# A change to a kernel

A Trainium2 kernel in raw Bass. Each change is traced through the code before it is run; then its result is given, and at the end why.

## The inputs

From the reference program:

~~~python
kernel_name = 'mk_gnn_preln_d2_gnn_r8_b7bef5'
~~~

The reference program's inputs, by name, type and shape:

~~~text
x: float32 [12500, 32]
src: int32 [200000]
dst: int32 [200000]
edge_attr_16: float32 [200000, 16]
L0_gnn_w1a: float32 [48, 96]
L0_gnn_b1a: float32 [96]
L0_gnn_w1b: float32 [96, 96]
L0_gnn_b1b: float32 [96]
L0_gnn_w2a: float32 [128, 48]
L0_gnn_b2a: float32 [48]
L0_gnn_w2b: float32 [48, 32]
L0_gnn_b2b: float32 [32]
~~~

## The kernel

This version passes the check below. Parts that the changes do not touch are left out, as marked.

~~~python
from contextlib import ExitStack
import concourse.bass as bass
from concourse import mybir
FP32 = mybir.dt.float32
BF16 = mybir.dt.bfloat16
FP16 = mybir.dt.float16
FP8 = mybir.dt.float8e3
U8 = mybir.dt.uint8
I32 = mybir.dt.int32
ALU = mybir.AluOpType
ACT = mybir.ActivationFunctionType
AX = mybir.AxisListType
P = 128
N = 12500
E = 200000
DN = 32
DE = 16
DI = DN + DE
DH = 2 * DI
STEPS = 10
ALPHA = 0.1
EPS = 1e-5
J = -(-N // P)
NP = P * J
NL = N - P * (J - 1)
G = 16
T = 1568
# ... lines 28 to 31 left out
ROUND = 12582912.0
ZB = 7
ZJ = J // ZB
ZW = ZJ * DN
SLOTS = 2
WD = 4
WBITS = 2
WINDOWS = NP // WD
WG = P // WD
WC = WD * J
TD = T + SLOTS * G
assert P == 1 << BITS and WD == 1 << WBITS and T == J * G and WC <= 512 and T % G == 0 and NP > N and EP >= E and J % ZB == 0 and ZW <= 512
def per_node(tile, d=DN):
    return tile.rearrange("p (j d) -> p j d", d=d)
def spread_over(column, d=DN):
    return column.unsqueeze(2).broadcast_to([P, J, d])
def row_vector(v):
    return v.rearrange("(a d) -> a d", a=1)
class Dram:
    def __init__(self, nc):
        dram = lambda name, shape, dt=FP32: nc.dram_tensor(name, shape, dt).ap()
        self.table = dram("row_table", (NP, DN))
        self.attrs = dram("attrs_padded", (EP, DE))
        self.keys = dram("edge_keys", (EP, 2))
        self.starts = dram("window_starts", (1, WINDOWS), I32)
        self.running = dram("running_sums", (P, TD, DH))
        self.counts = dram("edge_counts", (J + SLOTS, P, J, P), U8)
class Kept:
    def __init__(self, nc, ctx, dram, tag):
        self.tag, self.dram = tag, dram
        sb = lambda name, shape, dt=FP32: ctx.enter_context(nc.sbuf_tensor(f"{name}_{tag}", shape, dt))
        self.banks = ctx.enter_context(nc.psum_tensor(f"banks_{tag}", [P, 8, 512], FP32))
# ... lines 64 to 66 left out
        self.in_deg = sb("in_deg", [P, J])
        self.in_cap = sb("in_cap", [P, J])
        self.in_inv = sb("in_inv", [P, J])
        self.src_norm = sb("src_norm", [P, J])
        self.dst_norm = sb("dst_norm", [P, J])
        self.iota = sb("iota_row", [P, P])
        self.iota16 = sb("iota_row16", [P, P], BF16)
        self.ident = sb("identity", [P, P])
        self.zeros = sb("zeros", [P, 512])
        self.zeros16 = sb("zeros16", [P, P], BF16)
        self.w1a = sb("w1a_b1a", [P, DH])
# ... lines 78 to 82 left out
class Edges:
    def __init__(self, nc, ctx, tag):
        sb = lambda name, shape, dt=FP32: ctx.enter_context(nc.sbuf_tensor(f"{name}_{tag}", shape, dt))
        self.src = sb("src_ends", [P, T], I32)
        self.dst = sb("dst_ends", [P, T], I32)
        self.src_part = sb("src_part", [P, T])
        self.src_place = sb("src_place", [P, T])
        self.dst_part = sb("dst_part", [P, T])
        self.dst_place = sb("dst_place", [P, T])
def setup(nc, b, edges, ins):
    with ExitStack() as ctx:
        sem = lambda name: ctx.enter_context(nc.semaphore(f"{name}_{b.tag}"))
        sb = lambda name, shape, dt=FP32: ctx.enter_context(nc.sbuf_tensor(f"{name}_{b.tag}", shape, dt))
        filled, loaded, attrs_copied, iotas, ident_made, split = (
            sem("filled"), sem("loaded"), sem("attrs_copied"), sem("iotas"), sem("ident_made"), sem("split"))
        zero_rows = sb("zero_rows", [P, (EP - E) * DE // 64])
        iota_i = sb("iota_int", [P, P], I32)
        low, high = sb("end_low", [P, T], I32), sb("end_high", [P, T], I32)
        block = ctx.enter_context(nc.Block())
# ... lines 102 to 111 left out
            for tile, ends in ((edges.src, ins["src"]), (edges.dst, ins["dst"])):
# ... lines 113 to 127 left out
        def _(pool):
            nc.gpsimd.iota(iota_i[:, :], pattern=[[1, P]], base=0, channel_multiplier=0).then_inc(iotas, 1)
            nc.gpsimd.memset(b.ident[:, :], 0.0).then_inc(ident_made, 1)
            pool.wait_ge(ident_made, 1)
            nc.gpsimd.affine_select(out=b.ident[:, :], in_=b.ident[:, :], compare_op=ALU.not_equal, fill=1.0,
                                    base=0, pattern=[[-1, P]], channel_multiplier=1).then_inc(ident_made, 1)
            pool.wait_ge(ident_made, 2)
# ... lines 135 to 176 left out
        block = ctx.enter_context(nc.Block())
# ... lines 178 to 199 left out
        def _(act):
            act.wait_ge(done, 6)
            nc.scalar.sqrt(mean[:, :], var[:, :]).then_inc(rooted, 1)
def store_table(nc, b, tile):
    tag = b.tag
    with nc.semaphore(f"table_stored_{tag}") as stored, nc.Block() as block:
        @block.sync
        def _(sp):
            sp.dma_start(b.dram.table.rearrange("(p j) d -> p (j d)", j=J), tile[:, :]).then_inc(stored, 16)
            sp.wait_ge(stored, 16)
def degrees(nc, b, edges):
    with ExitStack() as ctx:
        sem = lambda name: ctx.enter_context(nc.semaphore(f"{name}_{b.tag}"))
        sb = lambda name, shape, dt=FP32: ctx.enter_context(nc.sbuf_tensor(f"{name}_{b.tag}", shape, dt))
        hot, used, summed, normed = sem("hot_made"), sem("hot_used"), sem("deg_summed"), sem("deg_normed")
        rooted = sem("deg_rooted")
        term, out_cap = sb("deg_newton", [P, J]), sb("out_cap", [P, J])
        part_hot = sb("part_hot", [P, 2, 2, G // 2, P], BF16)
        place_hot = sb("place_hot", [P, 2, 2, G // 2, J], BF16)
        count = b.banks
        block = ctx.enter_context(nc.Block())
# ... lines 221 to 243 left out
        def _(act):
            act.wait_ge(normed, 3)
            nc.scalar.sqrt(b.src_norm[:, :], out_cap[:, :]).then_inc(rooted, 1)
            nc.scalar.sqrt(b.dst_norm[:, :], b.in_cap[:, :]).then_inc(rooted, 1)
# ... lines 248 to 263 left out
def edge_sums(nc, b, edges, agg_tile, messages, s, tiles, third=None):
    idx, rows, turn, msg, part_hot, spread, w_third = tiles
    sums, work = b.banks, b.banks[:, ZB, :]
    sums_to = per_node(agg_tile[:, :], DH + 1) if messages else per_node(b.f[:, :])
    with nc.Block() as block:
# ... lines 269 to 272 left out
                pool.sem_inc(s["taken"], 1)
# ... lines 274 to 279 left out
            pool.inc_swdge_sem([s["gathered"]], [T * 16], mode="sub")
        if messages:
            @block.sync
            def _(sp):
                attrs = b.dram.attrs.rearrange("(p t) d -> p t d", t=T)
                with sp.Fori(0, T // G) as i:
                    sp.wait_ge(s["idx_ready"], i + 1)
                    sp.sem_inc(s["taken"], 1)
                    sp.dma_start(rows[:, :, DN:DI], attrs[:, bass.ds(i * G, G), :]).then_inc(s["attrs"], 16)
                    sp.wait_ge(s["attrs"], (i + 1) * 16)
                    sp.sem_inc(s["attrs_ready"], 1)
            @block.scalar
            def _(act):
                with act.Fori(0, T // G) as i:
                    for c in range(0, G, 2):
                        act.wait_ge(s["turned"], i * (G // 2) + c // 2 + 1)
                        nc.scalar.copy(turn[:, :], work[:, 0:P]).then_inc(s["turn_read"], 1)
# ... lines 297 to 302 left out
                nc.vector.tensor_copy(w_third[:, :], b.w1a[:, bass.ds(third * DN, DN)]).then_inc(s["ones"], 1)
# ... lines 304 to 312 left out
                        nc.vector.tensor_scalar(msg[:, r, :], work[:, 256:256 + DN], 0.0, None, ALU.max).then_inc(s["mix_read"], 1)
# ... lines 314 to 326 left out
                nc.vector.tensor_copy(to, sums[:, z, 0:ZW].rearrange("p (j d) -> p j d", d=DN)).then_inc(s["copied"], 1)
            dve.wait_ge(s["copied"], ZB)
        @block.tensor
        def _(pe):
# ... lines 331 to 335 left out
            pe.sem_inc(s["mix_read"], 1)
# ... lines 337 to 356 left out
            for z in range(ZB):
                last = zero(z, start=False, stop=True)
            last.then_inc(s["summed"], 1)
def node_mlp(nc, b, agg_tile):
    B = 2
    with ExitStack() as ctx:
        tag = b.tag
        sem = lambda name: ctx.enter_context(nc.semaphore(f"mlp_{name}_{tag}"))
        staged, turned, turn_read, agg_mixed, agg_read, hidden, hidden_read, out_made, out_added, filled = (
# ... lines 366 to 368 left out
        h_in = ctx.enter_context(nc.sbuf_tensor(f"h_in_{tag}", [P, B, DN], FP32))
# ... lines 370 to 372 left out
        mid = ctx.enter_context(nc.sbuf_tensor(f"mid_{tag}", [P, B * P], FP32))
        block = ctx.enter_context(nc.Block())
        ps = b.banks
        agg = per_node(agg_tile[:, :], DH + 1)
        h = per_node(b.h[:, :])
        @block.vector
        def _(dve):
# ... lines 380 to 384 left out
            with dve.Fori(0, J // B) as i:
                at = bass.ds(i * B, B)
# ... lines 387 to 398 left out
        def _(act):
            act.wait_ge(filled, 2)
            with act.Fori(0, J // B) as i:
                act.wait_ge(agg_mixed, i + 1)
                nc.scalar.copy(mix[:, :], ps[0:DH, 1, 0:B * P]).then_inc(agg_read, 1)
                act.wait_ge(hidden, i + 1)
                nc.scalar.activation(mid[0:DI, :], ps[0:DI, 2, 0:B * P], ACT.Relu, bias=b.b2a[:, :]).then_inc(hidden_read, 1)
        @block.tensor
        def _(pe):
            with pe.Fori(0, J // B) as i:
                pe.wait_ge(staged, 2 * i + 2)
                for c in range(B):
                    nc.tensor.transpose(ps[0:DH + 1, 0, c * P:(c + 1) * P], agg_in[:, c, :], b.ident[:, :])
                    last = nc.tensor.transpose(ps[0:DN, 4, c * P:(c + 1) * P], h_in[:, c, :], b.ident[:, :])
                last.then_inc(turned, 1)
                pe.wait_ge(turn_read, 2 * i + 2)
                nc.tensor.matmul(ps[0:DH, 1, 0:B * P], b.w1b[:, :], agg_t[:, :], start=True, stop=True).then_inc(agg_mixed, 1)
                pe.wait_ge(agg_read, i + 1)
                nc.tensor.matmul(ps[0:DI, 2, 0:B * P], b.w2a_h[:, :], h_t[:, :], start=True, stop=False)
                nc.tensor.matmul(ps[0:DI, 2, 0:B * P], b.w2a_agg[:, :], mix[:, :], start=False, stop=True).then_inc(hidden, 1)
                pe.wait_ge(hidden_read, i + 1)
                for c in range(B):
                    last = nc.tensor.matmul(ps[:, 3, c * DN:(c + 1) * DN], mid[0:65, c * P:(c + 1) * P], b.w2b[0:65, :],
                                            start=True, stop=True)
                last.then_inc(out_made, 1)
                pe.wait_ge(out_added, i + 1)
GATHER_SEMS = ("idx_ready", "taken", "rows_ready", "attrs", "attrs_ready", "turned", "turn_read", "ones", "mixed", "mix_read", "used", "hot",
               "summed", "copied", "scaled", "stored")
def general_layers(nc, b, edges, agg_tile):
    with ExitStack() as ctx:
        s = {name: ctx.enter_context(nc.semaphore(f"any_{name}")) for name in GATHER_SEMS}
        low, high = s["idx_ready"].num, s["stored"].num
        assert high - low == len(GATHER_SEMS) - 1
        s["gathered"] = ctx.enter_context(nc.semaphore("any_gathered"))
        sb = lambda name, shape, dt=FP32: ctx.enter_context(nc.sbuf_tensor(f"any_{name}", shape, dt))
        tiles = (sb("idx", [P, G], I32), sb("rows", [P, G, 64]), sb("turn", [P, P]), sb("msg", [P, 2, DN]),
                 sb("part_hot", [P, 2, P]), sb("spread", [P, 2, J * DN]), sb("w_third", [P, DN]))
        spread = tiles[5]
        def start_again():
            nc.gpsimd.sem_clear(range(low, high + 1))
            nc.all_engine_barrier()
        layer_norm_relu(nc, b, "in")
        store_table(nc, b, b.h)
        with nc.Fori(0, DH // DN) as third:
            edge_sums(nc, b, edges, agg_tile, True, s, tiles, third)
            start_again()
        node_mlp(nc, b, agg_tile)
        layer_norm_relu(nc, b, "mid")
        with nc.Block() as block:
            @block.vector
            def _(dve):
                nc.vector.tensor_copy(b.f[:, :], b.h[:, :]).then_inc(s["scaled"], 1)
                dve.wait_ge(s["scaled"], 1)
        start_again()
        with nc.Fori(0, STEPS) as step:
            with nc.Block() as block:
                @block.vector
                def _(dve):
                    nc.vector.tensor_tensor(per_node(spread[:, 0, :]), per_node(b.f[:, :]), spread_over(b.src_norm[:, :]),
                                            ALU.mult).then_inc(s["scaled"], 1)
                @block.sync
                def _(sp):
                    sp.wait_ge(s["scaled"], 1)
                    sp.dma_start(b.dram.table.rearrange("(p j) d -> p (j d)", j=J), spread[:, 0, :]).then_inc(s["stored"], 16)
                    sp.wait_ge(s["stored"], 16)
            start_again()
            edge_sums(nc, b, edges, agg_tile, False, s, tiles)
            start_again()
            with nc.Block() as block:
                @block.vector
                def _(dve):
                    combine(nc, dve, b, s["scaled"])
            start_again()
def combine(nc, dve, b, scaled):
    nc.vector.tensor_tensor(per_node(b.f[:, :]), per_node(b.f[:, :]), spread_over(b.dst_norm[:, :]), ALU.mult).then_inc(scaled, 1)
    dve.wait_ge(scaled, 1)
    nc.vector.tensor_scalar(b.f[:, :], b.f[:, :], 1.0 - ALPHA, None, ALU.mult).then_inc(scaled, 1)
    dve.wait_ge(scaled, 2)
    nc.vector.scalar_tensor_tensor(out=b.f[:, :], in0=b.h[:, :], scalar=ALPHA, in1=b.f[:, :], op0=ALU.mult,
                                   op1=ALU.add).then_inc(scaled, 1)
    dve.wait_ge(scaled, 3)
def store_result(nc, b, out):
    with nc.semaphore(f"result_added_{b.tag}") as added, nc.semaphore(f"result_stored_{b.tag}") as stored, nc.Block() as block:
        @block.vector
        def _(dve):
            nc.vector.tensor_tensor(b.f[:, :], b.f[:, :], b.x[:, :], ALU.add).then_inc(added, 1)
        @block.sync
        def _(sp):
            sp.wait_ge(added, 1)
# ... lines 488 to 493 stand in the diff
        edges = Edges(nc, ctx, "any")
        agg_tile = ctx.enter_context(nc.sbuf_tensor("agg_nodes_any", [P, J * (DH + 1)], FP32))
        setup(nc, b, edges, ins)
# ... lines 497 to 504 stand in the diff
    import numpy as np
    import concourse.bacc as bacc
    from concourse.bass_utils import run_bass_kernel_spmd
    nc = bacc.Bacc("TRN2", target_bir_lowering=False, num_devices=1)
    arrays, ins = {}, {}
    for name in INPUTS:
        a = np.ascontiguousarray(inputs[name])
        arrays[f"in_{name}"] = a
        ins[name] = nc.dram_tensor(f"in_{name}", a.shape, mybir.dt.from_np(a.dtype), kind="ExternalInput").ap()
    out = nc.dram_tensor("out_nodes", (N, DN), FP32, kind="ExternalOutput").ap()
    program(nc, ins, out)
    result = run_bass_kernel_spmd(nc, [arrays], core_ids=[0])
    return result.results[0]["out_nodes"]
~~~

## The check

Each version is built for the chip and then run in the instruction-level simulator with its race detector on. The run must end, and the outputs must be finite and agree with the reference within bounds. A version can fail by a data race, a semaphore race, a deadlock, NaN or inf, wrong values, a read of memory that it has not written, or a refusal by the build. The simulator fills memory that was never written with NaN and refuses most reads of bytes that still belong to an earlier tile.

## Change 1, to the kernel above

~~~diff
--- before.py
+++ after.py
@@ -488,6 +488,555 @@
             sp.dma_start(out[0:P * (J - 1), :].rearrange("(j p) d -> p j d", p=P), per_node(b.f[:, :])[:, 0:J - 1, :]).then_inc(stored, 16)
             sp.dma_start(out[P * (J - 1):N, :], b.f[0:NL, (J - 1) * DN:J * DN]).then_inc(stored, 16)
             sp.wait_ge(stored, 32)
+def prepare_sorted(nc, b, edges, ins, kept):
+    same, cont, last_row, unsorted = kept
+    with ExitStack() as ctx:
+        sem = lambda name: ctx.enter_context(nc.semaphore(f"{name}_{b.tag}"))
+        sb = lambda name, shape, dt=FP32: ctx.enter_context(nc.sbuf_tensor(f"{name}_{b.tag}", shape, dt))
+        made, keyed, first_in, summed, counted, moved, starts_out, starts_in, tri = (
+            sem("prep_made"), sem("keys_made"), sem("next_first_in"), sem("below_summed"), sem("prep_counted"),
+            sem("keys_stored"), sem("starts_stored"), sem("starts_turned"), sem("triangle_made"))
+        node = sb("dst_number", [P, T])
+        keys = sb("keys", [P, T, 2])
+        window = sb("dst_window", [P, T], I32)
+        inner = sb("dst_in_window", [P, T], I32)
+        window_f, inner_f = sb("dst_window_f", [P, T]), sb("dst_in_window_f", [P, T])
+        next_i, next_f = sb("next_first_int", [P, 1], I32), sb("next_first", [P, 1])
+        below, ones = sb("triangle", [P, P]), sb("ones", [P, P])
+        column, through = sb("column_count", [P, J]), sb("columns_through", [P, J])
+        start, last = sb("node_start", [P, J]), sb("node_last", [P, J])
+        part, turned_starts = sb("last_part", [P, J]), sb("turned_starts", [J, WG], I32)
+        drop = sb("drop_any", [P, T])
+        block = ctx.enter_context(nc.Block())
+        @block.gpsimd
+        def _(pool):
+            nc.gpsimd.memset(ones[:, :], 1.0).then_inc(tri, 1)
+            nc.gpsimd.memset(below[:, :], 1.0).then_inc(tri, 1)
+            pool.wait_ge(tri, 2)
+            nc.gpsimd.affine_select(out=below[:, :], in_=below[:, :], compare_op=ALU.is_gt, fill=0.0, base=0,
+                                    pattern=[[1, P]], channel_multiplier=-1).then_inc(tri, 1)
+        @block.sync
+        def _(sp):
+            sp.wait_ge(made, 1)
+            sp.dma_start(next_i[0:P - 2, :], ins["dst"][T:T * (P - 1)].rearrange("(p t) -> p t", t=T)[:, 0:1],
+                         allow_slow_non_contiguous=True).then_inc(first_in, 16)
+            sp.dma_start(next_i[P - 2:P - 1, :], ins["dst"][T * (P - 1):T * (P - 1) + 1].rearrange("(p t) -> p t", t=1)) \
+                .then_inc(first_in, 16)
+            sp.wait_ge(keyed, 2)
+            sp.dma_start(b.dram.keys.rearrange("(p t) k -> p (t k)", t=T), keys[:, :, :].rearrange("p t k -> p (t k)")) \
+                .then_inc(moved, 16)
+            sp.wait_ge(starts_in, 1)
+            sp.dma_start(b.dram.starts.rearrange("a (j w) -> (a j) w", w=WG), turned_starts[:, :]).then_inc(starts_out, 16)
+            sp.wait_ge(starts_out, 16)
+            sp.wait_ge(moved, 16)
+        @block.vector
+        def _(dve):
+            n = [0]
+            def step(ins_):
+                n[0] += 1
+                ins_.then_inc(made, 1)
+                dve.wait_ge(made, n[0])
+            step(nc.vector.memset(next_i[:, :], NP))
+            step(nc.vector.scalar_tensor_tensor(out=node[:, :], in0=edges.dst_place[:, :], scalar=float(P),
+                                                in1=edges.dst_part[:, :], op0=ALU.mult, op1=ALU.add))
+            step(nc.vector.memset(same[:, :], 0.0))
+            step(nc.vector.tensor_tensor(same[:, 1:T], node[:, 1:T], node[:, 0:T - 1], ALU.is_equal))
+            dve.wait_ge(first_in, 32)
+            step(nc.vector.tensor_copy(next_f[:, :], next_i[:, :]))
+            step(nc.vector.tensor_tensor(cont[:, :], next_f[:, :], node[:, T - 1:T], ALU.is_equal))
+            step(nc.vector.tensor_tensor(drop[:, 1:T], node[:, 1:T], node[:, 0:T - 1], ALU.is_lt))
+            step(nc.vector.tensor_tensor(drop[:, 0:1], next_f[:, :], node[:, T - 1:T], ALU.is_lt))
+            step(nc.vector.memset(unsorted[:, :], 0.0))
+            step(nc.vector.tensor_reduce(unsorted[:, 0:1], drop[:, :], AX.X, ALU.max))
+            step(nc.vector.tensor_scalar(window[:, :], edges.dst[:, :], WBITS, None, ALU.logical_shift_right))
+            step(nc.vector.tensor_scalar(inner[:, :], edges.dst[:, :], WD - 1, None, ALU.bitwise_and))
+            step(nc.vector.tensor_copy(window_f[:, :], window[:, :]))
+            step(nc.vector.tensor_copy(inner_f[:, :], inner[:, :]))
+            nc.vector.tensor_copy(keys[:, :, 0:1], edges.src_part[:, :].unsqueeze(2)).then_inc(keyed, 1)
+            step(nc.vector.scalar_tensor_tensor(out=inner_f[:, :], in0=edges.src_place[:, :], scalar=float(WD),
+                                                in1=inner_f[:, :], op0=ALU.mult, op1=ALU.add))
+            step(nc.vector.scalar_tensor_tensor(out=inner_f[:, :], in0=window_f[:, :], scalar=float(WC),
+                                                in1=inner_f[:, :], op0=ALU.mult, op1=ALU.add))
+            step(nc.vector.tensor_scalar(node[:, :], node[:, :], float(N), float(2 * NP * J), ALU.is_ge, ALU.mult))
+            nc.vector.tensor_tensor(keys[:, :, 1:2], inner_f[:, :].unsqueeze(2), node[:, :].unsqueeze(2), ALU.add).then_inc(keyed, 1)
+            dve.wait_ge(summed, 1)
+            step(nc.vector.tensor_copy(column[:, :], b.banks[:, 1, 0:J]))
+            step(nc.vector.tensor_tensor_scan(through[:, :], column[:, :], b.zeros[:, 0:J], 0.0, ALU.add, ALU.add))
+            step(nc.vector.tensor_tensor(start[:, :], through[:, :], column[:, :], ALU.subtract))
+            step(nc.vector.tensor_tensor(start[:, :], start[:, :], b.banks[:, 0, 0:J], ALU.add))
+            nc.vector.tensor_copy(column[:, :], start[:, :]).then_inc(counted, 1)
+            step(nc.vector.tensor_tensor(last[:, :], start[:, :], b.in_deg[:, :], ALU.add))
+            step(nc.vector.tensor_scalar(last[:, :], last[:, :], -1.0, 0.0, ALU.add, ALU.max))
+            step(nc.vector.tensor_scalar(part[:, :], last[:, :], 1.0 / T, 0.5 / T - 0.5, ALU.mult, ALU.add))
+            step(nc.vector.tensor_scalar(part[:, :], part[:, :], ROUND, None, ALU.add))
+            step(nc.vector.tensor_scalar(part[:, :], part[:, :], ROUND, None, ALU.subtract))
+            step(nc.vector.tensor_scalar(part[:, :], part[:, :], float(TD - T), float(TD - T), ALU.mult, ALU.add))
+            step(nc.vector.tensor_tensor(last_row[:, :], last[:, :], part[:, :], ALU.add))
+            dve.wait_ge(summed, 2)
+            step(nc.vector.tensor_copy(turned_starts[:, :].unsqueeze(2),
+                                       b.banks[0:J, 2, 0:P].rearrange("j (w d) -> j w d", d=WD)[:, :, 0:1]))
+            dve.sem_inc(starts_in, 1)
+            dve.wait_ge(keyed, 2)
+        @block.tensor
+        def _(pe):
+            pe.wait_ge(tri, 3)
+            nc.tensor.matmul(b.banks[:, 0, 0:J], below[:, :], b.in_deg[:, :], start=True, stop=True)
+            nc.tensor.matmul(b.banks[:, 1, 0:J], ones[:, :], b.in_deg[:, :], start=True, stop=True).then_inc(summed, 1)
+            pe.wait_ge(counted, 1)
+            nc.tensor.transpose(b.banks[0:J, 2, 0:P], start[:, :], b.ident[:, :]).then_inc(summed, 1)
+def messages_and_counts(nc, b, edges, same, tail):
+    Q = 4
+    QC, QW = G // Q, WG // Q
+    with ExitStack() as ctx:
+        sem = lambda name: ctx.enter_context(nc.semaphore(f"{name}_{b.tag}"))
+        sb = lambda name, shape, dt=FP32: ctx.enter_context(nc.sbuf_tensor(f"{name}_{b.tag}", shape, dt))
+        gathered = [sem(f"gathered{s}") for s in range(SLOTS)]
+        attrs_in = [sem(f"attrs_in{s}") for s in range(SLOTS)]
+        keys_in = [sem(f"keys_in{s}") for s in range(SLOTS)]
+        sums_out = [sem(f"sums_out{s}") for s in range(SLOTS)]
+        counts_out = [sem(f"counts_out{s}") for s in range(SLOTS)]
+        indexed, taken, passed, turned, turn_read, mixed, mix_read, summed = (
+            sem("indexed"), sem("rows_taken"), sem("passed"), sem("pairs_turned"), sem("pairs_read"), sem("mixed"),
+            sem("mix_read"), sem("run_summed"))
+        hot, counted, count_read, local_made, filled, starts_in, tailed = (
+            sem("window_hot"), sem("window_counted"), sem("counts_read"), sem("keys_local"), sem("loop_filled"),
+            sem("starts_loaded"), sem("tail_kept"))
+        idx = sb("idx", [P, SLOTS, G], I32)
+        rows = sb("rows", [P, SLOTS, G, 64])
+        turn = sb("turn", [P, 2, 2 * P])
+        sums = sb("run_sums", [P, SLOTS, G, DH])
+        starts = sb("starts", [1, WINDOWS], I32)
+        keys = sb("window_keys", [P, SLOTS, WG, 2])
+        local = sb("local_keys", [P, SLOTS, WG])
+        base = sb("window_base", [P, 1])
+        iota_i, iota_w = sb("iota_wide_int", [P, WC], I32), sb("iota_wide", [P, WC], FP16)
+        part_hot = sb("window_src_hot", [P, 2, QW, P], BF16)
+        place_hot = sb("window_place_hot", [P, 2, QW, WC], BF16)
+        stage = sb("count_stage", [P, SLOTS, J, P], U8)
+        block = ctx.enter_context(nc.Block())
+        T_BANK, M_BANK, C_BANK = (0, 1), 2, (4, 6)
+        n_loops = J // SLOTS
+        @block.gpsimd
+        def _(pool):
+            nc.gpsimd.iota(iota_i[:, :], pattern=[[1, WC]], base=0, channel_multiplier=0).then_inc(filled, 1)
+            with pool.Fori(0, n_loops) as i:
+                for s in range(SLOTS):
+                    g = i * SLOTS + s
+                    pool.wait_ge(turned, (g + 1) * Q)
+                    pool.sem_inc(taken, 1)
+                    nc.gpsimd.tensor_copy(idx[:, s, :], edges.src[:, bass.ds(g * G, G)]).then_inc(indexed, 1)
+                    pool.wait_ge(indexed, g + 1)
+                    pool.sem_inc(taken, 1)
+                    for c in range(G):
+                        pool.indirect_dma_start(out=rows[:, s, c, 0:DN], out_offset=None, in_=b.dram.table,
+                                                in_offset=bass.IndirectOffsetOnAxis(ap=idx[:, s, c:c + 1], axis=0)) \
+                            .then_inc(gathered[s], 16)
+        @block.sync
+        def _(sp):
+            sp.dma_start(starts[:, :], b.dram.starts).then_inc(starts_in, 16)
+            sp.wait_ge(starts_in, 16)
+            attrs = b.dram.attrs.rearrange("(p t) d -> p t d", t=T)
+            firsts = [sp.alloc_register(f"window_first{w}") for w in range(8)]
+            sp.wait_ge(filled, 6)
+            def store(s, at):
+                sp.dma_start(b.dram.running[:, bass.ds(at * G, G) if not isinstance(at, int) else slice(at * G, (at + 1) * G), :],
+                             sums[:, s, :, :]).then_inc(sums_out[s], 16)
+                sp.dma_start(b.dram.counts[bass.ds(at, 1)].rearrange("a p j c -> (a p) (j c)"),
+                             stage[:, s, :, :].rearrange("p j c -> p (j c)")).then_inc(counts_out[s], 16)
+            with sp.Fori(0, n_loops) as i:
+                for s in range(SLOTS):
+                    g = i * SLOTS + s
+                    sp.wait_ge(turned, (g + 1) * Q)
+                    sp.sem_inc(passed, 1)
+                    sp.dma_start(rows[:, s, :, DN:DI], attrs[:, bass.ds(g * G, G), :]).then_inc(attrs_in[s], 16)
+                    sp.wait_ge(summed, g * G + G + 1)
+                    sp.sem_inc(passed, 1)
+                    sp.wait_ge(count_read, (g + 1) * (WG // 2))
+                    sp.sem_inc(passed, 1)
+                    store(s, g)
+                    sp.wait_ge(hot, (g + 1) * (2 * WG))
+                    sp.sem_inc(passed, 1)
+                    for w in range(0, WG, 8):
+                        for k in range(0, 8, 4):
+                            sp.reg_load(firsts[k:k + 4], starts[0:1, bass.ds(g * WG + (w + k), 4)])
+                        for k in range(8):
+                            first = sp.snap(firsts[k], min_val=0, max_val=E)
+                            sp.dma_start(keys[:, s, w + k, :], b.dram.keys[bass.ds(first, P), :]).then_inc(keys_in[s], 16)
+            for s in range(SLOTS):
+                sp.wait_ge(summed, SLOTS * G + J * G - (SLOTS - 1 - s) * G)
+                sp.wait_ge(count_read, (SLOTS + J - (SLOTS - 1 - s)) * (WG // 2))
+                store(s, J + s)
+            for s in range(SLOTS):
+                sp.wait_ge(sums_out[s], (n_loops + 1) * 16)
+                sp.wait_ge(counts_out[s], (n_loops + 1) * 16)
+        @block.vector
+        def _(dve):
+            nc.vector.memset(rows[:, :, :, DN:64], 0.0).then_inc(filled, 1)
+            nc.vector.memset(sums[:, :, :, :], 0.0).then_inc(filled, 1)
+            nc.vector.memset(stage[:, :, :, :], 0).then_inc(filled, 1)
+            nc.vector.memset(base[:, :], 0.0).then_inc(filled, 1)
+            dve.wait_ge(filled, 5)
+            nc.vector.memset(rows[:, :, :, DI:DI + 1], 1.0).then_inc(filled, 1)
+            nc.vector.tensor_copy(iota_w[:, :], iota_i[:, :]).then_inc(filled, 1)
+            dve.wait_ge(filled, 7)
+            dve.sem_inc(hot, SLOTS * 2 * WG)
+            dve.sem_inc(summed, SLOTS * G)
+            with dve.Fori(0, n_loops) as i:
+                for s in range(SLOTS):
+                    g = i * SLOTS + s
+                    dve.wait_ge(keys_in[s], (i + 1) * (WG * 16))
+                    nc.vector.tensor_scalar(local[:, s, :].unsqueeze(2), keys[:, s, :, 1:2], base[:, :], None,
+                                            ALU.subtract).then_inc(local_made, 1)
+                    dve.wait_ge(local_made, g * 2 + 1)
+                    nc.vector.tensor_scalar(base[:, :], base[:, :], float(WG * WC), None, ALU.add).then_inc(local_made, 1)
+                    for q in range(Q):
+                        dve.wait_ge(counted, g * (WG // 2) + (q + 1) * (QW // 2))
+                        for w in range(QW):
+                            k = q * QW + w
+                            nc.vector.tensor_scalar(part_hot[:, q % 2, w, :], b.iota16[:, :], keys[:, s, k, 0:1], None,
+                                                    ALU.is_equal).then_inc(hot, 1)
+                            nc.vector.tensor_scalar(place_hot[:, q % 2, w, :], iota_w[:, :], float(k * WC), local[:, s, k:k + 1],
+                                                    ALU.add, ALU.is_equal).then_inc(hot, 1)
+                        for c in range(q * QC, (q + 1) * QC):
+                            if c % QC == 0:
+                                dve.wait_ge(mix_read, g * Q + q + 2)
+                            before = sums[:, s, c - 1, :] if c else sums[:, 1 - s, G - 1, :]
+                            dve.wait_ge(summed, SLOTS * G + g * G + c)
+                            nc.vector.scalar_tensor_tensor(out=sums[:, s, c, :], in0=before, scalar=same[:, bass.ds(g * G + c, 1)],
+                                                           in1=sums[:, s, c, :], op0=ALU.mult, op1=ALU.add).then_inc(summed, 1)
+            dve.wait_ge(summed, SLOTS * G + T)
+            nc.vector.tensor_copy(tail[:, :], sums[:, SLOTS - 1, G - 1, :]).then_inc(tailed, 1)
+            dve.wait_ge(tailed, 1)
+        @block.scalar
+        def _(act):
+            act.wait_ge(filled, 7)
+            act.sem_inc(turn_read, 1)
+            act.sem_inc(mix_read, 1)
+            act.sem_inc(count_read, SLOTS * (WG // 2))
+            with act.Fori(0, n_loops) as i:
+                for s in range(SLOTS):
+                    g = i * SLOTS + s
+                    def read_counts(r):
+                        at = C_BANK[r % 2]
+                        act.wait_ge(counted, SLOTS * (QW // 2) + g * (WG // 2) + (r + 1))
+                        act.sem_inc(passed, 1)
+                        to = stage[:, s, :, 2 * r * WD:(2 * r + 2) * WD].bitcast(FP8).rearrange("p j (w d) -> p w j d", d=WD)
+                        of = b.banks[:, at:at + 2, 0:WC].rearrange("p w (j d) -> p w j d", d=WD)
+                        nc.scalar.activation(to, of, ACT.Copy, scale=0.5, saturate=False).then_inc(count_read, 1)
+                    act.wait_ge(counts_out[s], (i + 1) * 16)
+                    act.wait_ge(sums_out[s], (i + 1) * 16)
+                    act.sem_inc(passed, 1)
+                    for q in range(Q):
+                        m = q % 2
+                        act.wait_ge(turned, SLOTS * Q + g * Q + (q + 1))
+                        nc.scalar.copy(turn[:, m, :], b.banks[:, T_BANK[m], 0:2 * P]).then_inc(turn_read, 1)
+                        read_counts(q * (QW // 2))
+                        read_counts(q * (QW // 2) + 1)
+                        act.wait_ge(mixed, 2 * g * Q + 2 * (q + 1))
+                        nc.scalar.activation(sums[:, s, q * QC:(q + 1) * QC, :].rearrange("p (k o) d -> p o k d", o=2),
+                                             b.banks[:, M_BANK:M_BANK + 2, 0:QC // 2 * DH].rearrange("p o (k d) -> p o k d", d=DH),
+                                             ACT.Relu).then_inc(mix_read, 1)
+                        read_counts(q * (QW // 2) + 2)
+                        read_counts(q * (QW // 2) + 3)
+        @block.tensor
+        def _(pe):
+            pe.sem_inc(turned, SLOTS * Q)
+            pe.sem_inc(counted, SLOTS * (QW // 2))
+            with pe.Fori(0, n_loops) as i:
+                for s in range(SLOTS):
+                    g = i * SLOTS + s
+                    def count(r):
+                        pe.wait_ge(hot, SLOTS * 2 * WG + g * (2 * WG) + 4 * (r + 1))
+                        pe.wait_ge(count_read, g * (WG // 2) + (r + WG - 1))
+                        for k in range(2):
+                            w = (2 * r + k) % QW
+                            m = (r // (QW // 2)) % 2
+                            last = nc.tensor.matmul(b.banks[:, C_BANK[r % 2] + k, 0:WC], part_hot[:, m, w, :],
+                                                    place_hot[:, m, w, :], start=True, stop=True)
+                        last.then_inc(counted, 1)
+                    pe.wait_ge(gathered[s], (i + 1) * (G * 16))
+                    pe.wait_ge(attrs_in[s], (i + 1) * 16)
+                    for q in range(Q):
+                        m = q % 2
+                        for k in range(QC // 2):
+                            c = q * QC + 2 * k
+                            last = nc.tensor.transpose(b.banks[:, T_BANK[m], k * P:(k + 1) * P],
+                                                       rows[:, s, c:c + 2, :].rearrange("p c d -> p (c d)"), b.ident[:, :])
+                        last.then_inc(turned, 1)
+                        count(q * (QW // 2))
+                        count(q * (QW // 2) + 1)
+                        pe.wait_ge(turn_read, g * Q + (q + 2))
+                        pe.wait_ge(mix_read, g * Q + (q + 1))
+                        for k in range(QC):
+                            at = 64 * (k % 2)
+                            last = nc.tensor.matmul(b.banks[:, M_BANK + k % 2, k // 2 * DH:(k // 2 + 1) * DH],
+                                                    turn[at:at + DI + 1, m, (k // 2) * P:(k // 2 + 1) * P],
+                                                    b.w1a[at:at + DI + 1, :], start=True, stop=True)
+                            if k >= QC - 2:
+                                last.then_inc(mixed, 1)
+                        count(q * (QW // 2) + 2)
+                        count(q * (QW // 2) + 3)
+def sums_of_nodes(nc, b, edges, agg_tile, cont, last_row, tail):
+    C = 7
+    with ExitStack() as ctx:
+        sem = lambda name: ctx.enter_context(nc.semaphore(f"{name}_{b.tag}"))
+        sb = lambda name, shape, dt=FP32: ctx.enter_context(nc.sbuf_tensor(f"{name}_{b.tag}", shape, dt))
+        fetched = [sem(f"fetched{s}") for s in range(SLOTS)]
+        pointed, copied, has_made, spread_made, carried, added, passed = (
+            sem("pointed"), sem("copied"), sem("has_made"), sem("carry_spread"), sem("carried"), sem("carry_added"),
+            sem("fetch_passed"))
+        idx, got = sb("last_idx", [P, SLOTS, C], I32), sb("last_rows", [P, SLOTS, C, DH])
+        has = sb("has_edges", [P, J])
+        end_hot, spread = sb("end_hot", [P, P]), sb("carry_rows", [P, J * DN])
+        block = ctx.enter_context(nc.Block())
+        agg = per_node(agg_tile[:, :], DH + 1)
+        rows_of = b.dram.running.rearrange("p t d -> (p t) d")
+        @block.gpsimd
+        def _(pool):
+            with pool.Fori(0, J // (C * SLOTS)) as i:
+                for s in range(SLOTS):
+                    g = i * SLOTS + s
+                    pool.wait_ge(copied, g + 1)
+                    pool.sem_inc(passed, 1)
+                    nc.gpsimd.tensor_copy(idx[:, s, :], last_row[:, bass.ds(g * C, C)]).then_inc(pointed, 1)
+                    pool.wait_ge(pointed, g + 1)
+                    pool.sem_inc(passed, 1)
+                    for c in range(C):
+                        pool.indirect_dma_start(out=got[:, s, c, :], out_offset=None, in_=rows_of,
+                                                in_offset=bass.IndirectOffsetOnAxis(ap=idx[:, s, c:c + 1], axis=0)) \
+                            .then_inc(fetched[s], 16)
+        @block.vector
+        def _(dve):
+            dve.sem_inc(copied, SLOTS)
+            nc.vector.tensor_scalar(has[:, :], b.in_deg[:, :], 0.0, None, ALU.is_gt).then_inc(has_made, 1)
+            nc.vector.tensor_scalar(end_hot[:, :], b.iota[:, :], edges.dst_part[:, T - 1:T], cont[:, :],
+                                    ALU.is_equal, ALU.mult).then_inc(has_made, 1)
+            dve.wait_ge(has_made, 2)
+            with dve.Fori(0, J // (C * SLOTS)) as i:
+                for s in range(SLOTS):
+                    g = i * SLOTS + s
+                    dve.wait_ge(fetched[s], (i + 1) * (C * 16))
+                    at = bass.ds(g * C, C)
+                    nc.vector.tensor_tensor(agg[:, at, 0:DH], got[:, s, :, :],
+                                            has[:, at].unsqueeze(2).broadcast_to([P, C, DH]), ALU.mult).then_inc(copied, 1)
+            dve.wait_ge(copied, SLOTS + J // C)
+            for third in range(DH // DN):
+                if third:
+                    dve.wait_ge(carried, third)
+                nc.vector.scalar_tensor_tensor(
+                    out=per_node(spread[:, :]), in0=spread_over(b.iota[:, 0:J]), scalar=edges.dst_place[:, T - 1:T],
+                    in1=tail[:, third * DN:(third + 1) * DN].unsqueeze(1).broadcast_to([P, J, DN]),
+                    op0=ALU.is_equal, op1=ALU.mult).then_inc(spread_made, 1)
+                dve.wait_ge(carried, third + 1)
+                for z in range(ZB):
+                    to = agg[:, z * ZJ:(z + 1) * ZJ, third * DN:(third + 1) * DN]
+                    nc.vector.tensor_tensor(to, to, b.banks[:, z, 0:ZW].rearrange("p (j d) -> p j d", d=DN),
+                                            ALU.add).then_inc(added, 1)
+                dve.wait_ge(added, (third + 1) * ZB)
+        @block.tensor
+        def _(pe):
+            for third in range(DH // DN):
+                pe.wait_ge(spread_made, third + 1)
+                if third:
+                    pe.wait_ge(added, third * ZB)
+                for z in range(ZB):
+                    last = nc.tensor.matmul(b.banks[:, z, 0:ZW], end_hot[:, :], spread[:, z * ZW:(z + 1) * ZW],
+                                            start=True, stop=True)
+                last.then_inc(carried, 1)
+SPLITS = 3
+WF = SPLITS * DN + 1
+TILES = 4
+HEAD = J % TILES
+BLOCKS = J // TILES
+KC = 14
+CHUNKS = J // KC
+assert HEAD == 2 and BLOCKS % 2 == 0 and J % KC == 0
+def propagate(nc, b, exact):
+    with ExitStack() as ctx:
+        sem = lambda name: ctx.enter_context(nc.semaphore(f"{name}_{b.tag}"))
+        sb = lambda name, shape, dt=FP32: ctx.enter_context(nc.sbuf_tensor(f"{name}_{b.tag}", shape, dt))
+        chunk_in = [sem(f"chunk_in{k}") for k in range(CHUNKS)]
+        head_in, prepared, started, swept, drained, folded, fresh, passed, chain, stacked = (
+            sem("head_in"), sem("prop_prepared"), sem("prop_started"), sem("chunk_used"), sem("block_drained"),
+            sem("block_folded"), sem("parts_fresh"), sem("sweep_passed"), sem("fresh_chain"), sem("stack_made"))
+        folds_read = sem("folds_read")
+        parts = sb("feature_parts", [P, 2, J, WF], BF16)
+        head = sb("head_counts", [P, HEAD, J, P], U8)
+        ring = sb("count_ring", [P, CHUNKS, TILES, KC, P], U8)
+        drain = sb("drained", [WF, 2, TILES * P])
+        stack = sb("stacked_identities", [WF, DN + 1])
+        gain = sb("target_gain", [P, J])
+        expect = sb("expected_in_deg", [P, J])
+        scaled, rest = sb("scaled", [P, TILES * DN]), sb("rest", [P, TILES * DN])
+        block = ctx.enter_context(nc.Block())
+        SWEEP, FOLD = (0, 1), (2, 3)
+        steps2 = STEPS // 2
+        CHAIN = 3 + 2 * SPLITS
+        @block.sync
+        def _(sp):
+            sp.dma_start(head[:, :, :, :].rearrange("p a j c -> p a (j c)"),
+                         b.dram.counts[SLOTS:SLOTS + HEAD].rearrange("a p j c -> p a (j c)")).then_inc(head_in, 16)
+            with sp.Fori(0, STEPS) as t:
+                with sp.Fori(0, BLOCKS) as m:
+                    for k in range(CHUNKS):
+                        sp.wait_ge(swept, t * (BLOCKS * CHUNKS) + m * CHUNKS + (k + 1))
+                        sp.sem_inc(passed, 1)
+                        sp.dma_start(ring[:, k, :, :, :].rearrange("p a j c -> p a (j c)"),
+                                     b.dram.counts[bass.ds(m * TILES + (SLOTS + HEAD), TILES), :, k * KC:(k + 1) * KC, :]
+                                     .rearrange("a p j c -> p a (j c)")).then_inc(chunk_in[k], 16)
+            for k in range(CHUNKS):
+                sp.wait_ge(chunk_in[k], STEPS * BLOCKS * 16)
+        @block.gpsimd
+        def _(pool):
+            nc.gpsimd.memset(stack[:, :], 0.0).then_inc(stacked, 1)
+            for k in range(SPLITS):
+                pool.wait_ge(stacked, k + 1)
+                nc.gpsimd.affine_select(out=stack[:, 0:DN], in_=stack[:, 0:DN], compare_op=ALU.not_equal, fill=2.0,
+                                        base=-k * DN, pattern=[[-1, DN]], channel_multiplier=1).then_inc(stacked, 1)
+            nc.gpsimd.affine_select(out=stack[:, DN:DN + 1], in_=stack[:, DN:DN + 1], compare_op=ALU.not_equal, fill=2.0,
+                                    base=-SPLITS * DN, pattern=[[0, 1]], channel_multiplier=1).then_inc(stacked, 1)
+            pool.wait_ge(prepared, 1)
+            nc.gpsimd.affine_select(out=expect[:, J - 1:J], in_=expect[:, J - 1:J], compare_op=ALU.is_ge, fill=0.0,
+                                    base=NL - 1, pattern=[[0, 1]], channel_multiplier=-1).then_inc(stacked, 1)
+        @block.scalar
+        def _(act):
+            def drain_block(n, parity, cols):
+                nc.scalar.copy(drain[:, parity, 0:cols], b.banks[0:WF, SWEEP[parity], 0:cols]).then_inc(drained, 1)
+            act.sem_inc(drained, 1)
+            act.wait_ge(started, 1)
+            drain_block(0, 0, HEAD * P)
+            with act.Fori(0, STEPS) as t:
+                with act.Fori(0, BLOCKS // 2) as mm:
+                    for odd in (1, 0):
+                        act.wait_ge(swept, (t * BLOCKS + mm * 2) * CHUNKS + (3 - odd) * CHUNKS)
+                        act.wait_ge(folded, t * (BLOCKS + 1) + mm * 2 + (2 - odd))
+                        drain_block(None, odd, TILES * P)
+                act.wait_ge(started, t + 2)
+                act.wait_ge(folded, (t + 1) * (BLOCKS + 1) + 1)
+                drain_block(None, 0, HEAD * P)
+        @block.vector
+        def _(dve):
+            nc.vector.tensor_copy(expect[:, :], b.in_deg[:, :]).then_inc(prepared, 1)
+            nc.vector.memset(parts[:, :, :, SPLITS * DN:WF], 1.0).then_inc(prepared, 1)
+            nc.vector.tensor_scalar(gain[:, :], b.dst_norm[:, :], 1.0 - ALPHA, None, ALU.mult).then_inc(prepared, 1)
+            nc.vector.tensor_tensor(per_node(b.f[:, :]), per_node(b.h[:, :]), spread_over(b.src_norm[:, :]), ALU.mult).then_inc(prepared, 1)
+            for k in range(SPLITS):
+                dve.wait_ge(prepared, 4 + 2 * k)
+                part = parts[:, 0, :, k * DN:(k + 1) * DN]
+                nc.vector.tensor_copy(part, per_node(b.f[:, :])).then_inc(prepared, 1)
+                if k < SPLITS - 1:
+                    dve.wait_ge(prepared, 5 + 2 * k)
+                    nc.vector.tensor_tensor(per_node(b.f[:, :]), per_node(b.f[:, :]), part, ALU.subtract).then_inc(prepared, 1)
+            dve.wait_ge(stacked, SPLITS + 3)
+            dve.sem_inc(folds_read, 1)
+            def new_features(n, side, parity, at, tiles):
+                dve.wait_ge(folded, n + 2)
+                got = per_node(b.banks[:, FOLD[parity], 0:tiles * (DN + 1)], DN + 1)
+                where = at if isinstance(at, slice) else bass.ds(at, tiles)
+                t1, t2 = per_node(scaled[:, 0:tiles * DN]), per_node(rest[:, 0:tiles * DN])
+                f, h = per_node(b.f[:, :])[:, where, :], per_node(b.h[:, :])[:, where, :]
+                spread = lambda column: column[:, where].unsqueeze(2).broadcast_to([P, tiles, DN])
+                steps = [0]
+                def step(ins_):
+                    steps[0] += 1
+                    ins_.then_inc(chain, 1)
+                    dve.wait_ge(chain, n * CHAIN + steps[0])
+                step(nc.vector.tensor_tensor(exact[:, where].unsqueeze(2), got[:, :, DN:DN + 1], expect[:, where].unsqueeze(2),
+                                             ALU.is_equal))
+                step(nc.vector.tensor_tensor(t1, got[:, :, 0:DN], spread(gain), ALU.mult))
+                dve.sem_inc(folds_read, 1)
+                step(nc.vector.scalar_tensor_tensor(out=f, in0=h, scalar=ALPHA, in1=t1, op0=ALU.mult, op1=ALU.add))
+                step(nc.vector.tensor_tensor(t1, f, spread(b.src_norm), ALU.mult))
+                for k in range(SPLITS):
+                    part = parts[:, 1 - side, where, k * DN:(k + 1) * DN]
+                    of, left = (t1, t2) if k % 2 == 0 else (t2, t1)
+                    step(nc.vector.tensor_copy(part, of))
+                    if k < SPLITS - 1:
+                        step(nc.vector.tensor_tensor(left, of, part, ALU.subtract))
+                assert steps[0] == CHAIN
+                dve.sem_inc(fresh, 1)
+            with dve.Fori(0, steps2) as tt:
+                for side in range(2):
+                    n = (tt * 2 + side) * (BLOCKS + 1)
+                    new_features(n, side, 0, slice(0, HEAD), HEAD)
+                    with dve.Fori(0, BLOCKS // 2) as mm:
+                        for odd in (1, 0):
+                            new_features(n + (mm * 2 + (2 - odd)), side, odd, mm * (2 * TILES) + (HEAD + (1 - odd) * TILES), TILES)
+        @block.tensor
+        def _(pe):
+            def sweep_tile(bank, cols, side, j, matrix):
+                return nc.tensor.matmul(b.banks[0:WF, bank, 0:cols], parts[:, side, j, :], matrix.bitcast(FP8),
+                                        start=(j == 0), stop=(j == J - 1))
+            def fold(parity, tiles):
+                for a in range(tiles):
+                    last = nc.tensor.matmul(b.banks[:, FOLD[parity], a * (DN + 1):(a + 1) * (DN + 1)],
+                                            drain[:, parity, a * P:(a + 1) * P], stack[:, :], start=True, stop=True)
+                last.then_inc(folded, 1)
+            def head_block(side, known, before):
+                for j in range(J):
+                    if j in before:
+                        before[j]()
+                    if (j - HEAD) % TILES == 0 or j == 0:
+                        known(0 if j == 0 else (j - HEAD) // TILES + 1)
+                    last = sweep_tile(SWEEP[0], HEAD * P, side, j, head[:, :, j, :])
+                return last
+            pe.wait_ge(stacked, SPLITS + 3)
+            pe.wait_ge(head_in, 16)
+            pe.sem_inc(swept, CHUNKS)
+            pe.wait_ge(prepared, 3 + 2 * SPLITS)
+            pe.sem_inc(folded, 1)
+            head_block(0, lambda n: None, {}).then_inc(started, 1)
+            with pe.Fori(0, steps2) as tt:
+                for side in range(2):
+                    t = tt * 2 + side
+                    with pe.Fori(0, BLOCKS // 2) as mm:
+                        for odd in (1, 0):
+                            u = 1 if odd else 0
+                            n = t * (BLOCKS + 1) + mm * 2 + (1 - u)
+                            for k in range(CHUNKS):
+                                pe.wait_ge(chunk_in[k], (t * BLOCKS + mm * 2 + (1 - u) + 1) * 16)
+                                if k == 0:
+                                    pe.wait_ge(drained, n + 1)
+                                pe.sem_inc(passed, 1)
+                                for j in range(k * KC, (k + 1) * KC):
+                                    last = sweep_tile(SWEEP[u], TILES * P, side, j, ring[:, k, :, j - k * KC, :])
+                                last.then_inc(swept, 1)
+                                if k == 0:
+                                    pe.wait_ge(drained, n + 2)
+                                    pe.wait_ge(folds_read, n + 1)
+                                    pe.sem_inc(passed, 1)
+                                    fold(1 - u, TILES)
+                    last_n = t * (BLOCKS + 1) + BLOCKS
+                    def known(n_block, side=side, last_n=last_n):
+                        pe.wait_ge(fresh, last_n - BLOCKS + n_block + 1)
+                        pe.sem_inc(passed, 1)
+                    def last_fold(last_n=last_n):
+                        pe.wait_ge(drained, last_n + 2)
+                        pe.wait_ge(folds_read, last_n + 1)
+                        pe.sem_inc(passed, 1)
+                        fold(0, TILES)
+                    pe.wait_ge(drained, last_n + 2)
+                    pe.sem_inc(passed, 1)
+                    head_block(1 - side, known, {KC: last_fold}).then_inc(started, 1)
+def needs_general(nc, b, exact, unsorted, flag):
+    with nc.semaphore("flag_made") as made, nc.semaphore("flag_turned") as turned, \
+            nc.sbuf_tensor("bad_rows", [P, 2], FP32) as bad, nc.Block() as block:
+        @block.vector
+        def _(dve):
+            nc.vector.tensor_reduce(bad[:, 0:1], exact[:, :], AX.X, ALU.min).then_inc(made, 1)
+            dve.wait_ge(made, 1)
+            nc.vector.tensor_scalar(bad[:, 0:1], bad[:, 0:1], -1.0, 1.0, ALU.mult, ALU.add).then_inc(made, 1)
+            dve.wait_ge(made, 2)
+            nc.vector.tensor_tensor(bad[:, 0:1], bad[:, 0:1], unsorted[:, :], ALU.max).then_inc(made, 1)
+            dve.wait_ge(turned, 1)
+            nc.vector.tensor_reduce(bad[0:1, 1:2], b.banks[0:1, 0, 0:P], AX.X, ALU.max).then_inc(made, 1)
+            dve.wait_ge(made, 4)
+            nc.vector.tensor_copy(flag[:, :], bad[0:1, 1:2]).then_inc(made, 1)
+            dve.wait_ge(made, 5)
+        @block.tensor
+        def _(pe):
+            pe.wait_ge(made, 3)
+            nc.tensor.matmul(b.banks[0:1, 0, 0:P], bad[:, 0:1], b.ident[:, :], start=True, stop=True).then_inc(turned, 1)
 def general_way(nc, ins, out, dram):
     with ExitStack() as ctx:
         b = Kept(nc, ctx, dram, "any")
@@ -497,8 +1046,35 @@
         degrees(nc, b, edges)
         general_layers(nc, b, edges, agg_tile)
         store_result(nc, b, out)
+def fast_way(nc, ins, out, dram, flag):
+    with ExitStack() as ctx:
+        b = Kept(nc, ctx, dram, "fast")
+        exact = ctx.enter_context(nc.sbuf_tensor("counts_exact", [P, J], FP32))
+        unsorted = ctx.enter_context(nc.sbuf_tensor("unsorted", [P, 1], FP32))
+        with ExitStack() as edge_ctx:
+            sb = lambda name, shape: edge_ctx.enter_context(nc.sbuf_tensor(name, shape, FP32))
+            edges = Edges(nc, edge_ctx, "fast")
+            same, cont, last_row, tail = sb("same_target", [P, T]), sb("run_goes_on", [P, 1]), sb("last_row", [P, J]), sb("last_sums", [P, DH])
+            setup(nc, b, edges, ins)
+            degrees(nc, b, edges)
+            layer_norm_relu(nc, b, "in")
+            store_table(nc, b, b.h)
+            prepare_sorted(nc, b, edges, ins, (same, cont, last_row, unsorted))
+            messages_and_counts(nc, b, edges, same, tail)
+            agg_tile = sb("agg_nodes_fast", [P, J * (DH + 1)])
+            sums_of_nodes(nc, b, edges, agg_tile, cont, last_row, tail)
+            node_mlp(nc, b, agg_tile)
+        layer_norm_relu(nc, b, "mid")
+        propagate(nc, b, exact)
+        needs_general(nc, b, exact, unsorted, flag)
+        store_result(nc, b, out)
 def program(nc, ins, out):
-    general_way(nc, ins, out, Dram(nc))
+    dram = Dram(nc)
+    with nc.sbuf_tensor("general_flag", [1, 1], I32) as flag:
+        fast_way(nc, ins, out, dram, flag)
+        bad = nc.values_load(flag[0:1, 0:1], min_val=0, max_val=1)
+        with nc.If(bad > 0):
+            general_way(nc, ins, out, dram)
 INPUTS = ["x", "src", "dst", "edge_attr_16", "L0_gnn_w1a", "L0_gnn_b1a", "L0_gnn_w1b", "L0_gnn_b1b",
           "L0_gnn_w2a", "L0_gnn_b2a", "L0_gnn_w2b", "L0_gnn_b2b"]
 def kernel(**inputs):
~~~

### Trace

1. The hunks in order.
 - Hunk 1 adds `prepare_sorted` (PSUM banks 0 to 2, DRAM keys and starts), `messages_and_counts` (banks 0 to 7, DRAM running and counts), `sums_of_nodes` (banks 0 to 6), `propagate` (sweep banks 0 and 1, fold banks 2 and 3) and `needs_general` (bank 0).
 - Hunk 2 adds `fast_way`. `program` now runs it first, loads `flag`, and runs `general_way` under `nc.If`.

2. Constants: J=98, T=1568, G=16, SLOTS=2, WG=32, WC=392, WINDOWS=3136, TD=1600, BLOCKS=24, KC=14, CHUNKS=7. EP stands in left-out lines; `(p t)` views make it 200704.

3. `prepare_sorted`. `below[p,m]` is 1 for m>p, so bank 0 gives the nodes below within a column; the scan minus `column` gives the columns before. `next_i` is filled with NP, then two DMAs wait `made` 1, and the vector engine waits `first_in` 32, the full count of both. `keys` is stored after `keyed` 2. `starts_in` rises only after the turned copy has been waited for. The largest key is about 1.23M plus 2.46M, below 2^24, so fp32 holds it exactly.

4. Could `b.dram.keys[bass.ds(first, P), :]` run out of bounds? `max_val=E` gives 200000+128=200128, below 200704. This needs the padding edges to sit at a node in the last window; the padding fill is in left-out lines.

5. `messages_and_counts`, row slots. The pool waits `turned >= (g+1)*4` against an initial 8: g=0 and g=1 pass at once, and g=2 needs 12, tile 0's transposes. PE waits `gathered[s]` for (i+1)*256 and `attrs_in[s]` for (i+1)*16, both full totals. Columns 32 to 63 are filled before `filled` 6, which precedes the attribute DMA, so no column of a transpose is unwritten.

6. Run sums. `sp.wait_ge(summed, g * G + G + 1)` with initial 32: g=2 waits 49, meaning tile 0 done and the first sum of tile 1 done, the last reader of slot 0's final row. ACT overwrites the slot only after `sums_out[s]`. At g=0 the store writes the zero fill to running rows 0 to 15; the last stores, at J and J+1, wait 1584 and 1600. `last_row` adds 32 per partition to match.

7. Count banks. PE `count(r)` waits `count_read >= 16g+r+31`; the initial 32 makes that round r-2 read, which frees pair (4,5) or (6,7). ACT waits `counted >= 8+16g+r+1`. The vector engine refills hot buffer q%2 at `counted >= 16g+4(q+1)`, which is 8+16g+4(q-1): the four rounds of q-2, the buffer's last use, are done. At g=97 the same arithmetic holds. T banks 0 and 1 and M banks 2 and 3 are covered by `turn_read` and `mix_read` with initial 1. No engine pair meets in one bank.

8. Is `base` read stale at the next tile? Its add increments `local_made`, and the next subtraction does not wait for that value. The Trainium skill's Vector page warns that back-to-back same-engine dependence is unsafe. Here, though, 64 hot operations and 16 sums, whose `summed` values the engine itself waits on, lie between.

9. Deadlock in that block? SP at g=2 needs tile 1's first sum, which needs store 1 and keys 1, both issued at g=1. ACT at g needs store g, which needs only counts of g-2. No cycle appears.

10. `sums_of_nodes`. 7 trips of 2 slots; `copied` starts at 2, and idx slot 0 is rewritten at `copied` 3, after its fetches landed. The carry loop pairs `carried` third+1 with `added` third*7. `spread` is rewritten after `carried`, so the matmuls have read it.

11. `propagate`, sweeps. `swept` starts at 7; ring chunk 0 of block 1 is loaded at 8, after block 0 used it. Block 0 uses bank 1 at `drained` 1; block 1 uses bank 0 at `drained` 2, after the head was drained. ACT waits 14 and 21 for the first pair, and `folded` 1 and 2. After 24 blocks `drained` is 26 = last_n+2, so bank 0 is free for `head_block`. `last_fold` at j=14 precedes `known(4)`, and `known(24)` at j=94 needs fresh 25, which that fold feeds. No deadlock.

12. Feature sides: `parts[:, 1 - side]` is rewritten only after a fold issued behind the previous step's sweep on that side. `CHAIN` is 9 and the counted steps are 4+3+2=9. `prepared` reaches 9, which PE awaits.

13. Is `drain` read before it is written? At t=0, n=0, `fold(1 - u, TILES)` reads `drain[:, 0, 0:512]`, but only `drain_block(0, 0, HEAD * P)` has written it, columns 0 to 255. Columns 256 to 511 were not written under that name. Their products land in bank 2, columns 66 to 131, and `new_features(n, side, 0, slice(0, HEAD), HEAD)` reads only 0 to 65. The outputs are untouched unless the read itself is refused or meets NaN.

14. What holds those bytes, if tensors stack in order? Past the shared part, `parts` 38024, `head` 25088 and `ring` 50176 put `drain` at about 113288 to 117384. In the edge phase, edges and its companions take about 44.7 KB and the message tiles before `stage` about 55 KB, so `stage` spans about 99.7 to 124.8 KB. `drain` then falls on initialised count bytes, small finite floats when read as fp32. NaN is thus unlikely, and a refusal would need tracking per tensor name. This remains the open risk.

15. Operands. Counts are halved into FP8 and the stack uses 2.0. bf16 stationary against fp8 moving data is not fp32 mixing; the Trainium skill does not say it is barred. Outputs are at most 512 columns, in one bank. DMAs and the pool touch no PSUM. The `[P, 4, P]` moving view totals 512 elements.

16. Space: the messages phase takes about 125 KB and `propagate` about 120 KB above the kept tiles, with three 12.5 KB feature tiles among them. Both are clear of 208 KiB.

17. Flag: `exact` is filled for all 98 columns, `unsorted` has one column, and `made` runs 1 to 5 with the matmul at 3. `flag` is written before the block ends and is read after it. A window with more than 128 edges fails the exact test and sends the run to `general_way`.

18. Weighing: the semaphore counts agree at first, middle and last trips. The riskiest access is the first fold's columns 256 to 511 of `drain`. It is closed for values by `b.banks[:, FOLD[parity], 0:tiles * (DN + 1)]` with tiles 2, and probably for NaN by the earlier `stage` bytes. A pass is forecast, with an unwritten read as the chief alternative.

Verdict before the run: it passes the check (chance of passing: 71 in 100).

### Result

The version read memory that it had not written, or went out of bounds.

~~~text
RuntimeError: Attempt to read data for sbuf tensor drained_fast (id: 99) accessed memory that's potentially conflicting with
  - count_stage_fast (line 592, 
~~~

## Trying a fix

Step 13 found this fault, and step 14 named the stale owner: the message's `drained_fast` is `drain`, and `count_stage_fast` is `stage`. The message is cut after line 592. The repair must write columns 256 to 511 of parity 0 before the first fold.

~~~diff
--- before.py
+++ after.py
@@ -899,4 +899,5 @@
             nc.gpsimd.affine_select(out=expect[:, J - 1:J], in_=expect[:, J - 1:J], compare_op=ALU.is_ge, fill=0.0,
                                     base=NL - 1, pattern=[[0, 1]], channel_multiplier=-1).then_inc(stacked, 1)
+            nc.gpsimd.memset(drain[:, 0, HEAD * P:TILES * P], 0.0).then_inc(stacked, 1)
         @block.scalar
         def _(act):
@@ -928,5 +929,5 @@
                     dve.wait_ge(prepared, 5 + 2 * k)
                     nc.vector.tensor_tensor(per_node(b.f[:, :]), per_node(b.f[:, :]), part, ALU.subtract).then_inc(prepared, 1)
-            dve.wait_ge(stacked, SPLITS + 3)
+            dve.wait_ge(stacked, SPLITS + 4)
             dve.sem_inc(folds_read, 1)
             def new_features(n, side, parity, at, tiles):
@@ -981,5 +982,5 @@
                     last = sweep_tile(SWEEP[0], HEAD * P, side, j, head[:, :, j, :])
                 return last
-            pe.wait_ge(stacked, SPLITS + 3)
+            pe.wait_ge(stacked, SPLITS + 4)
             pe.wait_ge(head_in, 16)
             pe.sem_inc(swept, CHUNKS)
~~~

The first fold now reads zeros in columns 256 to 511. `stacked` ends at 7, and both full waits ask for 7. PE passes its wait before `started`, so every ACT write to `drain` follows the fill. Pool needs only `prepared` 1, so no cycle arises, and no space is added. A later fault in `propagate` or `needs_general`, hidden by the stop, is the remaining risk. Chance of passing: 86 in 100.

The patched version passed the check.

The run confirms that the fill and the two raised waits together cure the fault for the check; neither wait was tested alone, and no chip ran the patched version. PE's first sweep now also waits for the fill. The zeros feed only products that the vector engine never reads, so the patch changes no output and only quiets the check. "must write columns 256 to 511" is too strong: folding `HEAD` tiles on the first trip, split off from the loop, would avoid the read too.

## Why change 1 failed

The check's printed rule decides it: most reads of bytes that still belong to an earlier tile are refused, and the message shows this one refused, although its result is not used. Before the change there was no `propagate` and no `drain`, so no full-width fold followed a shorter block.

On a chip the stray products would stay apart, each tile coming from its own matmul, and the next parity-0 fold overwrites all 132 columns with `start=True`.

On a chip. Only the checker objects to this; by the code and the pages no harm to the result on a chip follows (not run).

The trace in hindsight. Step 13 found the exact read, its columns and the trip. Step 14 then set the wrong test: finite "initialised count bytes" answer the danger of NaN, but not the refusal. It left that as something that "would need tracking per tensor name", although the check as printed refuses most reads of bytes that still belong to an earlier tile. With step 14's own overlap, that sentence makes the failure likely.

Step 18 rightly closed the access "for values", but it still forecast a pass: `tiles * (DN + 1)` bounds what the vector engine reads from PSUM, not what PE reads from SBUF, so it does not answer the refusal. Step 9's claim that store g "needs only counts of g-2" leaves out SP's wait on `summed`, which also needs the first sum of tile g-1; that sum waits on the store and keys of g-1, so no cycle follows. The trace named no second fault, and the patched version's run showed none.

To carry over. When a pipeline's first, shorter block fills only part of a buffer that a full-width consumer then reads, compare the columns written with those read on the first trip; under this check, most reads of an unwritten part lying on an earlier tensor's bytes are refused, even if the product is discarded.
